# A change to a kernel

A Trainium2 kernel in raw Bass. Each change is traced through the code before it is run; then its result is given, and at the end why.

## The kernel

This version passes the check below. Parts that the changes do not touch are left out, as marked.

~~~python
from collections import namedtuple
from contextlib import ExitStack
import concourse.bass as bass
from concourse import mybir
ALU = mybir.AluOpType
ACT = mybir.ActivationFunctionType
AX_X = mybir.AxisListType.X
F32 = mybir.dt.float32
BF16 = mybir.dt.bfloat16
U32 = mybir.dt.uint32
P = 128
BANK = 512
QUAD = 32
FP4_BLOCK = 16
LN_EPS = 1e-5
SCALE_FLOOR = 1e-12
# ... lines 17 to 23 stand in the diff
Job = namedtuple("Job", "name src val sq mag tot res sc nb divided squared done")
class Steps:
    def __init__(self, eng, sem):
        self.eng, self.sem, self.count, self.last = eng, sem, 0, None
    def did(self, instruction, signal=None, value=None):
        if signal is None:
            self.count += 1
            signal, value = self.sem, self.count
        instruction.then_inc(signal, 1)
        self.last = signal, value
        return self.last
    def after(self, step=None):
        signal, value = step or self.last
        self.eng.wait_ge(signal, value)
# ... lines 38 to 41 left out
        self.count, self.last = 0, None
def xattn_fp4_ffn_kernel(nc, x, ctx, mask, wq, bq, wk, bk, wv, bv, wo, bo, w_gate, w_up, w_down, out):
    BATCH, SEQ, D = x.shape
    KEYS = ctx.shape[1]
    INNER = w_gate.shape[0]
    DK = 32
    HEADS = D // DK
    KC = D // P
    IC = INNER // P
# ... lines 51 to 60 stand in the diff
    CW = INNER // CHUNKS
    HALF = INNER // 2
    SM_SCALE = float(DK) ** -0.5
    HI, LO = 0, 1
    PRODUCTS = [(HI, HI), (HI, LO), (LO, HI)]
    h_fills = [range(c, min(c + 4, IC)) for c in range(0, IC, 4)]
    H_KS = [range(0, 2 * CW // P), range(2 * CW // P, IC)]
    H_PARTS = [slice(ks.start * P, ks.stop * P) for ks in H_KS]
    x_t = x.rearrange("b (t p) d -> (b t) p d", p=P)
    out_t = out.rearrange("b (t p) d -> (b t) p d", p=P)
    mask_t = mask.rearrange("a b (t p) k -> (a b t) p k", p=P)
    k_scratch = nc.dram_tensor("k_scratch", [BATCH, P, 2 * GROUPS * KEYS], BF16, kind="Internal").ap()
    v_scratch = nc.dram_tensor("v_scratch", [BATCH, KEYS, 2 * D], BF16, kind="Internal").ap()
    x1_scratch = nc.dram_tensor("x1_scratch", [TILES, P, D], F32, kind="Internal").ap()
    with ExitStack() as es:
        def sb(name, shape, dt=F32):
            return es.enter_context(nc.sbuf_tensor(name, shape, dt))
        def sem(name):
            return es.enter_context(nc.semaphore(name))
        psum = es.enter_context(nc.psum_tensor("psum", [P, 8, BANK], F32))
        bank = [psum[:, n, :] for n in range(8)]
# ... lines 82 to 97 stand in the diff
        bq_col = sb("bq_col", [P, GROUPS])
        bk_col = sb("bk_col", [P, GROUPS])
        bv_col = sb("bv_col", [P, KC])
        bv_rep = sb("bv_rep", [P, 2, KC, P], BF16)
        bo_all = sb("bo_all", [P, D])
        io_room = sb("io_room", [P, 4, D])
        x_in, xb, xn, out_sb = (io_room[:, n, :] for n in range(4))
        t_room = sb("t_room", [P, 4, 2, KC, P], BF16)
        xnT, qT, oT, xqT = (t_room[:, n] for n in range(4))
        halves = sb("halves", [P, 3, 2, D], BF16)
        xn_h, o_h, xq_h = (halves[:, n] for n in range(3))
        mask_raw = sb("mask_raw", [P, KEYS], mask.dtype)
# ... lines 110 to 120 stand in the diff
        ln = [[sb(f"ln{n}_{what}", [P, w]) for what, w in
               (("stats", 6), ("mean_var", 2), ("var_eps", 1), ("rstd", 1), ("shift", 1))] for n in range(2)]
        (ln1_stats_sb, ln1_mean_var, ln1_var_eps, ln1_rstd_sb, ln1_shift), \
            (ln2_stats_sb, ln2_mean_var, ln2_var_eps, ln2_rstd_sb, ln2_shift) = ([t[:] for t in tensors] for tensors in ln)
        minus_half = sb("minus_half", [P, 1])
        eps = sb("eps", [P, 1])
        q_room = sb("q_room", [P, 5, D])
        xn2, xv, o_sb, xs, xq = (q_room[:, n, :] for n in range(5))
# ... lines 129 to 131 left out
        h, hv, hm, hs, hq = (h_room[:, n * INNER:(n + 1) * INNER] for n in range(5))
        h_h = [hm.bitcast(BF16)[:, 2 * part.start:2 * part.stop].rearrange("p (s w) -> p s w", s=2) for part in H_PARTS]
        h_sq = sb("h_sq", [P, INNER], BF16)
        x_sq = sb("x_sq", [P, D], BF16)
        h_sc = sb("h_sc", [P, 2, 4, len(H_KS[1]) * P // FP4_BLOCK])
# ... lines 137 to 145 left out
        k_all = k_room.rearrange("p (b s g k) -> p b s g k", b=BATCH, s=2, g=GROUPS)
        v_all = v_room[0:KEYS].rearrange("p (b s d) -> p b s d", b=BATCH, s=2)
        attn_raw = [t.rearrange("p (n k) -> p n k", n=KC) for t in (
            q_room[:, 0:4, :].rearrange("p n k -> p (n k)"),
            t_room[:].rearrange("p a b c d -> p (a b c d)").bitcast(F32),
            wq_room.bitcast(F32), ph_room[:, 0:w_size].bitcast(F32))]
        wo_bv = q_room[:, 4, :]
# ... lines 153 to 163 stand in the diff
             "consts_done biases_done prep_ps prep_hi prep_lo "
             "bk_ready w_val w_square w_grid w_sum w_sub w_quant w_ps w_hi w_lo").split())
        (mask_ready, xb_ready, ln1_stats, ln1_rstd, xn_ready, xn_hi, xn_lo, q_ps, qT_hi, qT_lo,
         s_ps, s_max, exp_done, p0_hi, p1_hi, p0_lo, p1_lo, pv_done, o_ready, o_hi, o_lo, o_ps, x1_done,
         ln2_stats, ln2_rstd, xn2_ready, xq_val, xq_square, xq_ready, xq_hi, xq_lo) = (
# ... lines 169 to 176 left out
        pT_loaded, p_hi, p_lo = (pT0_loaded, pT1_loaded), (p0_hi, p1_hi), (p0_lo, p1_lo)
# ... lines 178 to 196 left out
        WOVEN = sum(len(points) for points in WEAVE)
# ... lines 198 to 200 left out
        def blocks(t):
            return t.rearrange("p (b k) -> p b k", k=FP4_BLOCK)
        def spread(sc, row, nb):
            return sc[:, row, 0:nb].unsqueeze(2).to_broadcast([P, nb, FP4_BLOCK])
        def existing(t):
            return t if not isinstance(t, int) or 0 <= t < TILES else None
        def roles(s):
            return [existing(s + ahead) for ahead in (-2, -1, 0, 1, 2, 3)]
        def tiles(eng, step, gate_up, weights_end):
            rows = iter(range(1, WOVEN + 1))
# ... lines 211 to 222 left out
        @block.sync
        def _(sp):
            def down_rows(i):
# ... lines 226 to 242 stand in the diff
            sp.dma_start(attn_raw[1], wv.rearrange("(n p) k -> p n k", p=P)).then_inc(wv_loaded, 16)
            down_rows(1)
            sp.dma_start(attn_raw[2], wq.rearrange("(n p) k -> p n k", p=P)).then_inc(wq_loaded, 16)
            sp.dma_start(attn_raw[3], wo.rearrange("(n p) k -> p n k", p=P)).then_inc(wo_loaded, 16)
            sp.dma_start(bo_all[:], bo.rearrange("(a d) -> a d", a=1).to_broadcast([P, D])).then_inc(bo_loaded, 16)
            down_rows(2)
            sp.wait_ge(prep_lo, KEYS_DONE)
            sp.dma_start(k_scratch.rearrange("b p w -> p b w"), k_all.rearrange("p b s g k -> p b (s g k)")).then_inc(kv_stored, 16)
            down_rows(3)
            sp.wait_ge(prep_lo, VALUES_DONE)
            sp.dma_start(v_scratch.rearrange("b p w -> p b w"), v_all.rearrange("p b s d -> p b (s d)")).then_inc(kv_stored, 16)
            def gate_up_rows(i):
                sp.wait_ge(w_val, 2 * i + 2 * KC)
                sp.dma_start(raw[:, 0:D], w_gate[bass.ds(i * P, P), :]).then_inc(w_loaded, 16)
                sp.dma_start(raw[:, D:2 * D], w_up[bass.ds(i * P, P), :]).then_inc(w_loaded, 16)
            gate_up_rows(0)
# ... lines 259 to 274 stand in the diff
                    sp.wait_ge(semaphore, value)
                    sp.sem_inc(waits_passed, 1)
            def one(dram, t):
                return dram[bass.ds(t, 1)].rearrange("a p d -> (a p) d")
            def transposed(dst, halves, loaded):
                sp.dma_start_transpose(dst, halves).then_inc(loaded, 16)
            def step(n, j, weave=lambda point: None, values=None, keys=None):
# ... lines 282 to 297 stand in the diff
                    sp.dma_start(one(out_t, e), out_sb).then_inc(out_stored, 16)
                if d is not None:
# ... lines 300 to 337 stand in the diff
                    after(xq_lo, a + 1)
                    after(gu_ps, a * CHUNKS)
                    transposed(xqT.rearrange("p s k t -> p (s k) t"), xq_h.rearrange("p s d -> p (s d)"), xqT_loaded)
                if f is not None:
                    after(hA_lo, f + 1)
                    after(downA_done, f)
                    transposed(hT[0].rearrange("p s k t -> p (s k) t"), h_h[0].rearrange("p s w -> p (s w)"), hA_loaded)
            rows = iter(range(2, WOVEN + 2))
# ... lines 346 to 362 left out
            first = TILES - TPB
            step(first, 0, values=BATCH - 1)
            with sp.Fori(1, TPB - 2) as j:
                step(first + j, j)
            for n in range(TILES - 2, TILES + 4):
                step(n, n - first)
            sp.wait_ge(out_stored, 16 * TILES)
        @block.gpsimd
# ... lines 371 to 379 stand in the diff
            own.after()
            own.did(pool.affine_select(out=ident[:], in_=ident[:], compare_op=ALU.not_equal, fill=1.0, base=0,
                                       pattern=[[-1, P]], channel_multiplier=1))
            own.after()
            own.did(pool.tensor_copy(ident_b[:], ident[:]), consts_done, 1)
            own.restart()
            def split_bv():
                own.did(pool.tensor_copy(bv_rep[:, HI], bv_col[:].unsqueeze(2).to_broadcast([P, KC, P])))
                own.after()
                own.did(pool.tensor_tensor(bv_rep[:, LO], bv_col[:].unsqueeze(2).to_broadcast([P, KC, P]),
                                           bv_rep[:, HI], ALU.subtract), biases_done, 1)
            def weight_end(half, width, at, *hq_free):
                cols = slice(half * width, (half + 1) * width)
                pool.wait_ge(w_sum, at)
                own.did(pool.tensor_tensor(hs[:, cols], hm[:, cols], hs[:, cols], ALU.subtract), w_sub, at)
                own.after()
# ... lines 396 to 402 stand in the diff
                               *((prep_ps, fills.index(("down", (i - 1, half + 1))) + 1) if i else ()))
                if i == 0:
                    pool.wait_ge(bias_loaded, 16 * 3)
                    split_bv()
            own.restart()
            for half in range(2):
# ... lines 409 to 418 left out
            def step(e, d, f, a, n, m, weave=lambda point: None):
# ... lines 420 to 423 left out
                if a is not None:
                    if isinstance(a, int) and a == 0:
                        pool.wait_ge(prep_lo, len(fills))
                    pool.wait_ge(xr_loaded, 16 * a + 16)
# ... lines 428 to 437 left out
        def _(pe):
            pe.wait_ge(consts_done, 1)
            waited = set()
            def split_product(dst, left, right, first=True, last=True):
                for n, (i, j) in enumerate(PRODUCTS):
                    ins = pe.matmul(dst, left(i), right(j), start=first and n == 0,
                                    stop=last and n == len(PRODUCTS) - 1)
                return ins
            for n, (kind, what) in enumerate(fills):
# ... lines 447 to 476 left out
                elif kind == "down":
                    i, m = what
                    pe.wait_ge(w_quant, 2 * i + (1 if m == 0 else 2))
                    for c, k in enumerate(h_fills[m]):
                        ins = pe.transpose(ps[:, c * P:(c + 1) * P], hq[:, k * P:(k + 1) * P], ident[:])
                else:
                    pe.wait_ge(prep_lo, WO)
                    pe.wait_ge(biases_done, 1)
                    for kc in range(KC):
                        ins = split_product(ps[:], lambda s: bv_rep[:, s, kc, :], lambda s: woT[:, s, kc, :],
                                            kc == 0, kc == KC - 1)
                ins.then_inc(prep_ps, 1)
            pe.wait_ge(prep_lo, len(fills))
            def gate_up(i):
                for half in range(2):
                    pe.wait_ge(w_quant, 2 * i + 2 * KC + half + 1)
                    at_least(pe, w_lo, 2 * i + half - 1)
                    for kc in range(KC):
                        ins = pe.transpose(rows_ps[half][:, kc * P:(kc + 1) * P],
                                           hq[:, half * D + kc * P:half * D + (kc + 1) * P], ident[:])
                    ins.then_inc(w_ps, 1)
            def weights_end():
                pe.wait_ge(w_lo, 2 * IC)
            gate_up(0)
            def step(e, d, f, a, n, m, weave=lambda point: None):
                def gate_up_chunk(c):
                    cols = slice(c * CW, (c + 1) * CW)
                    for kc in range(KC):
                        for i, j in PRODUCTS:
                            for which, ps in ((0, gate_ps[c]), (1, up_ps[c])):
                                ins = pe.matmul(ps[:, 0:CW], xqT[:, i, kc, :], wguT[:, which, j, kc, cols],
                                                start=(kc == 0 and i == j), stop=(kc == KC - 1 and i == LO))
                    ins.then_inc(gu_ps, 1)
                def down_part(part):
                    for n, k in enumerate(H_KS[part]):
# ... lines 512 to 517 stand in the diff
                    for g in range(GROUPS):
                        for kc in range(KC):
                            ins = split_product(q_bank[:, g * P:(g + 1) * P], lambda s: wqT[:, s, kc, g * P:(g + 1) * P],
# ... lines 521 to 551 stand in the diff
                    for kc in range(KC):
                        ins = split_product(o_bank, lambda s: oT[:, s, kc, :], lambda s: woT[:, s, kc, :],
                                            kc == 0, kc == KC - 1)
                    ins.then_inc(o_ps, 1)
                if f is not None:
                    pe.wait_ge(h_done, f * CHUNKS + 1)
                    gate_up_chunk(1)
                if d is not None:
                    pe.wait_ge(hA_loaded, 16 * d + 16)
                    at_least(pe, out_ready, d)
                    down_part(0).then_inc(downA_done, 1)
# ... lines 563 to 569 stand in the diff
                if d is not None:
                    pe.wait_ge(hB_loaded, 16 * d + 16)
                    down_part(1).then_inc(down_done, 1)
                weave("end")
            tiles(pe, step, gate_up, weights_end)
        @block.scalar
        def _(act):
            act.dma_start(bq_col[:], bq.rearrange("(g p) -> p g", p=P), allow_slow_non_contiguous=True).then_inc(bias_loaded, 16)
            act.dma_start(bk_col[:], bk.rearrange("(g p) -> p g", p=P), allow_slow_non_contiguous=True).then_inc(bias_loaded, 16)
            act.dma_start(bv_col[:], bv.rearrange("(g p) -> p g", p=P), allow_slow_non_contiguous=True).then_inc(bias_loaded, 16)
            def square(dst, val, ready, ready_at, done):
                act.wait_ge(ready, ready_at)
                act.activation(dst, val, ACT.Square, scale=GRID_SLOPE).then_inc(done, 1)
            def weight_grid(half, width, at):
                cols = slice(half * width, (half + 1) * width)
                square(h_sq[:, cols], hv[:, cols], w_val, at, w_square)
                act.wait_ge(w_square, at)
                at_least(act, w_sub, at - 2)
                act.activation(hm[:, cols], h_sq[:, cols], ACT.Identity, bias=GRID_BASE).then_inc(w_grid, 1)
            n = 0
            for kind, what in plan:
# ... lines 591 to 596 left out
                ps = bank[n % 8]
# ... lines 598 to 609 left out
                elif kind == "values":
                    ins = act.copy(v_all[:, what, HI], ps[0:KEYS, :])
                elif kind == "down":
                    i, m = what
                    ks = h_fills[m]
                    ins = act.copy(wdT[:, HI, ks.start:ks.stop, i * P:(i + 1) * P],
                                   ps[:, 0:len(ks) * P].rearrange("p (k n) -> p k n", k=len(ks)))
                else:
                    ins = act.copy(wo_bv, ps[:])
                ins.then_inc(prep_hi, 1)
                n += 1
            def gate_up_high(i, half):
                act.wait_ge(w_ps, 2 * i + half + 1)
                act.copy(wguT[:, half, HI, :, bass.ds(i * P, P)],
                         rows_ps[half][:].rearrange("p (k n) -> p k n", k=KC)).then_inc(w_hi, 1)
# ... lines 625 to 631 left out
            act.wait_ge(kv_stored, 32)
            def weights_end():
                gate_up_high(IC - 1, 0)
                gate_up_high(IC - 1, 1)
            gate_up(0, first=True)
            def step(e, d, f, a, n, m, weave=lambda point: None):
                def silu_chunk(c):
                    act.wait_ge(gu_ps, f * CHUNKS + (c + 1))
                    at_least(act, h_done, f * CHUNKS + (c - 1))
                    act.activation(silu_g[:, c % 2, :], gate_ps[c][:, 0:CW], ACT.Silu).then_inc(silu_done, 1)
# ... lines 642 to 663 stand in the diff
                        act.wait_ge(bias_loaded, 16 * 3)
                    for g in range(GROUPS):
                        ins = act.activation(qT[:, HI, g, :], q_bank[:, g * P:(g + 1) * P], ACT.Identity,
                                             bias=bq_col[:, g:g + 1])
                    ins.then_inc(qT_hi, 1)
                if d is not None:
                    square(h_sq[:, H_PARTS[1]], hv[:, H_PARTS[1]], hB_val, d + 1, hB_square)
                if m is not None:
                    act.wait_ge(ln1_rstd, m + 1)
                    at_least(act, xnT_loaded, 16 * m)
                    act.activation(xn, x_in, ACT.Identity, bias=ln1_shift, scale=ln1_rstd_sb)\
# ... lines 675 to 697 stand in the diff
                       .then_inc(xn2_ready, 1)
                if f is not None:
# ... lines 700 to 702 left out
                weave("first")
# ... lines 704 to 708 left out
                if a is not None:
                    act.wait_ge(xq_ready, a + 1)
                    at_least(act, xqT_loaded, 16 * a)
                    act.copy(xq_h[:, HI], xq).then_inc(xq_hi, 1)
                if f is not None:
# ... lines 714 to 717 left out
                    act.copy(h_h[0][:, HI], hq[:, H_PARTS[0]]).then_inc(hA_hi, 1)
            tiles(act, step, gate_up, weights_end)
        @block.vector
        def _(dve):
            own = Steps(dve, dve_step)
            def low(dst, ps, high, signal, value):
                return own.did(dve.tensor_tensor(dst, ps, high, ALU.subtract), signal, value)
            marks = {}
            def step_of(job, instruction, signal=()):
                marks[job.name] = own.did(instruction, *signal)
            def top(job, source=None):
                if source:
                    dve.wait_ge(*source)
                step_of(job, dve.tensor_reduce(job.sc[:, 0, 0:job.nb], blocks(job.src), AX_X, ALU.max,
# ... lines 732 to 749 stand in the diff
            def second_round(job):
                own.after(marks[job.name])
# ... lines 752 to 758 stand in the diff
                return Job(name, *part, h_sc[:, name], (cols.stop - cols.start) // FP4_BLOCK,
                           divided, squared, done)
            def weight_jobs(width, before):
                return [h_room_job(s, raw, slice(s * width, (s + 1) * width),
# ... lines 763 to 814 left out
            def gate_up_low(i, half):
                dve.wait_ge(w_hi, 2 * i + half + 1)
# ... lines 817 to 836 left out
            def step(e, d, f, a, n, m, weave=lambda point: None):
                ha = hb = xj = None
                if f is not None:
                    ha = h_room_job(0, h, H_PARTS[0], (hA_val, f + 1), (hA_square, f + 1), (hA_ready, f + 1))
                if d is not None:
                    hb = h_room_job(1, h, H_PARTS[1], (hB_val, d + 1), (hB_square, d + 1), (hB_ready, d + 1))
                if a is not None:
                    xj = Job("x", xn2, xv, x_sq[:], None, xs, xq, x_sc[:], D // FP4_BLOCK,
                             (xq_val, a + 1), (xq_square, a + 1), (xq_ready, a + 1))
                def first_norm():
                    dve.wait_ge(x_loaded, 16 * m + 16)
# ... lines 848 to 850 left out
                def q_low():
                    dve.wait_ge(qT_hi, n + 1)
                    for g in range(GROUPS - 1):
                        dve.scalar_tensor_tensor(qT[:, LO, g, :], q_bank[:, g * P:(g + 1) * P], bq_col[:, g:g + 1],
                                                 qT[:, HI, g, :], ALU.add, ALU.subtract)
                    g = GROUPS - 1
# ... lines 857 to 869 stand in the diff
                    low(dst[:, LO], whole, dst[:, HI], low_done, tile + 1)
                def h_chunk(c):
                    dve.wait_ge(silu_done, f * CHUNKS + (c + 1))
# ... lines 873 to 888 stand in the diff
                    dve.wait_ge(xb_ready, a + 1)
                    own.did(dve.tensor_tensor(x1_new[:], o_bank, xb, ALU.add), x1_done, a + 1)
                def second_norm():
                    dve.wait_ge(x1_done, a + 1)
                    own.did(dve.bn_stats(ln2_stats_sb, x1_new[:]))
                    own.after()
                    own.did(dve.bn_aggr(ln2_mean_var, ln2_stats_sb), ln2_stats, a + 1)
                def tile_out():
                    dve.wait_ge(down_done, e + 1)
# ... lines 898 to 941 stand in the diff
                run(f, first_round, ha)
                run(f, second_round, ha)
                run(f, rescale, ha)
                run(f, h_chunk, 3)
                run(f, half_low, h_h[0], hq[:, H_PARTS[0]], hA_hi, hA_lo, f)
# ... lines 947 to 969 left out
~~~

## The check

Each version is built for the chip and then run in the instruction-level simulator with its race detector on. The run must end, and the outputs must be finite and agree with the reference within bounds. A version can fail by a data race, a semaphore race, a deadlock, NaN or inf, wrong values, a read of memory that it has not written, or a refusal by the build. The simulator fills memory that was never written with NaN and refuses most reads of bytes that still belong to an earlier tile.

## Change 1, to the kernel above

~~~diff
--- before.py
+++ after.py
@@ -17,7 +17,7 @@
 MASKED = -float(2 ** 60)
 GRID_BASE = 307.0 * 2 ** 14
 GRID_SLOPE = (0.175 * 2 ** 22) ** 0.5
-TIES_DOWN = 1.0 + 2.0 ** -22
+TIES_DOWN = 1.0 - 2.0 ** -22
 def at_least(eng, sem, value):
     if not isinstance(value, int) or value > 0:
         eng.wait_ge(sem, value)
@@ -51,10 +51,10 @@
     GH = P // DK
     GROUPS = HEADS // GH
     GW = GH * KEYS
-    PC = -(-GW // P)
-    VW = P + GH
-    V_BLOCKS = [(c, h, max(c * P, h * KEYS), min((c + 1) * P, (h + 1) * KEYS)) for c in range(PC)
-                for h in range(GH) if max(c * P, h * KEYS) < min((c + 1) * P, (h + 1) * KEYS)]
+    KJ = -(-KEYS // DK)
+    KW = KJ * DK
+    VW = DK + 1
+    V_LOADS = 16 * KJ * GH
     TILES = BATCH * SEQ // P
     TPB = SEQ // P
     CHUNKS = 4
@@ -82,16 +82,18 @@
         gate_ps = [bank[0], bank[0], bank[2], bank[0]]
         up_ps = [bank[1], bank[1], bank[3], bank[1]]
         rows_ps = bank[0:2]
-        down_ps = bank[4]
-        score_ps = [psum[:, 2:4, :], psum[:, 5:7, :]]
-        pv_ps = psum[:, 5:7, :].rearrange("p a (b w) -> p (a b) w", b=2)
+        head_ps = bank[2:6]
+        score_ps = psum[:, 2:6, 0:GROUPS * KEYS].rearrange("p r (g k) -> p r g k", g=GROUPS)
+        pv_ps = psum[:, 2:6, 0:GROUPS * VW].rearrange("p r (g w) -> p r g w", g=GROUPS)
+        down_ps = bank[6]
         q_bank = o_bank = bank[7]
+        quarter = [slice(r * DK, (r + 1) * DK) for r in range(GH)]
         wqT = sb("wqT", [P, 2, KC, D], BF16)
         woT = sb("woT", [P, 2, KC, D], BF16)
         wguT = sb("wguT", [P, 2, 2, KC, INNER], BF16)
         wdT = sb("wdT", [P, 2, IC, D], BF16)
-        k_cur = sb("k_cur", [P, 2, GROUPS, GW], BF16)
-        v_cur = sb("v_cur", [P, PC, 2, GROUPS, VW], BF16)
+        k_cur = sb("k_cur", [P, 2, GROUPS, KEYS], BF16)
+        v_cur = sb("v_cur", [P, 2, GROUPS, KJ, VW + 1], BF16)
         ident = sb("ident", [P, P])
         ident_b = sb("ident_b", [P, P], BF16)
         ones_b = sb("ones_b", [3 * QUAD, P], BF16)
@@ -110,11 +112,11 @@
         mask_b = sb("mask_b", [P, KEYS], BF16)
         neg_max = sb("neg_max", [P, HEADS])
         inv_sum = sb("inv_sum", [P, HEADS])
-        probs = sb("probs", [P, HEADS, KEYS])
-        p_h = sb("p_h", [P, 2, 2, GROUPS // 2, PC * P], BF16)
-        ph_room = sb("ph_room", [P, 2 * (GROUPS * PC + IC) * P], BF16)
-        pT = ph_room[:, 0:2 * GROUPS * PC * P].rearrange("p (a s g c t) -> p a s g c t", a=2, s=2, g=GROUPS // 2, c=PC)
-        hT_room = ph_room[:, 2 * GROUPS * PC * P:]
+        probs = sb("probs", [P, HEADS, KW])
+        p_h = sb("p_h", [P, 2, 2, KJ, GROUPS // 2 * P], BF16)
+        ph_room = sb("ph_room", [P, 2 * (GROUPS * KJ + IC) * P], BF16)
+        pT = ph_room[:, 0:2 * GROUPS * KJ * P].rearrange("p (a s j g t) -> p a s j g t", a=2, s=2, j=KJ, g=GROUPS // 2)
+        hT_room = ph_room[:, 2 * GROUPS * KJ * P:]
         hT = [hT_room[:, 2 * ks.start * P:2 * ks.stop * P].rearrange("p (s k t) -> p s k t", s=2, k=len(ks)) for ks in H_KS]
         x1_new = sb("x1_new", [P, D])
         x1_cur = sb("x1_cur", [P, D])
@@ -153,11 +155,11 @@
         ctx_raw = io_room[0:KEYS, :, :]
         assert BATCH == 4 and ends[-1] <= 4 * KC * INNER
         (wk_loaded, ctx_loaded, wv_loaded, wq_loaded, wo_loaded, bias_loaded, bo_loaded, w_loaded,
-         kv_stored, ones_loaded, k_loaded, v_loaded, x_loaded, xr_loaded, mask_loaded, x1_stored, x1_loaded, out_stored,
+         kv_stored, k_loaded, v_loaded, x_loaded, xr_loaded, mask_loaded, x1_stored, x1_loaded, out_stored,
          xnT_loaded, oT_loaded, xqT_loaded, pT0_loaded, pT1_loaded, hA_loaded, hB_loaded, waits_passed) = (
              sem(n) for n in (
                  "wk_loaded ctx_loaded wv_loaded wq_loaded wo_loaded bias_loaded bo_loaded w_loaded "
-                 "kv_stored ones_loaded k_loaded v_loaded x_loaded xr_loaded mask_loaded x1_stored x1_loaded out_stored "
+                 "kv_stored k_loaded v_loaded x_loaded xr_loaded mask_loaded x1_stored x1_loaded out_stored "
                  "xnT_loaded oT_loaded xqT_loaded pT0_loaded pT1_loaded hA_loaded hB_loaded waits_passed").split())
         (consts_done, biases_done, prep_ps, prep_hi, prep_lo,
          bk_ready, w_val, w_square, w_grid, w_sum, w_sub, w_quant, w_ps, w_hi, w_lo) = (sem(n) for n in (
@@ -226,17 +228,16 @@
                 at_least(sp, w_val, 2 * i)
                 sp.dma_start(raw[:], w_down[i * P:(i + 1) * P, :]).then_inc(w_loaded, 16)
             def load_keys(b):
-                for h in range(GH):
-                    q = slice(h * DK, (h + 1) * DK)
-                    sp.dma_start(k_cur[q, :, :, h * KEYS:(h + 1) * KEYS].rearrange("p s g k -> p (s g) k"),
-                                 k_scratch[bass.ds(b, 1), q].rearrange("a p (n k) -> (a p) n k", k=KEYS))\
-                        .then_inc(k_loaded, 16)
+                sp.dma_start(k_cur[:].rearrange("p s g k -> p (s g k)"),
+                             k_scratch[bass.ds(b, 1)].rearrange("a p w -> (a p) w")).then_inc(k_loaded, 16)
             def load_values(b):
-                for c, h, first, end in V_BLOCKS:
-                    row = first - c * P
-                    sp.dma_start(v_cur[row:row + end - first, c, :, :, h * DK:(h + 1) * DK].rearrange("p s g d -> p (s g) d"),
-                                 v_scratch[bass.ds(b, 1), first - h * KEYS:end - h * KEYS].rearrange(
-                                     "a k (n h d) -> (a k) n h d", h=GH, d=DK)[:, :, h]).then_inc(v_loaded, 16)
+                for j in range(KJ):
+                    keys = slice(j * DK, min((j + 1) * DK, KEYS))
+                    for r in range(GH):
+                        row = r * DK
+                        sp.dma_start(v_cur[row:row + keys.stop - keys.start, :, :, j, 0:DK].rearrange("p s g d -> p (s g) d"),
+                                     v_scratch[bass.ds(b, 1), keys].rearrange("a k (n r d) -> (a k) n r d", r=GH, d=DK)[:, :, r])\
+                            .then_inc(v_loaded, 16)
             down_rows(0)
             sp.dma_start(attn_raw[0], wk.rearrange("(n p) k -> p n k", p=P)).then_inc(wk_loaded, 16)
             sp.dma_start(ctx_raw, ctx.rearrange("b k d -> k b d")).then_inc(ctx_loaded, 16)
@@ -259,16 +260,11 @@
             sp.dma_start(x_in, x_t[0]).then_inc(x_loaded, 16)
             sp.dma_start(xb, x_t[0]).then_inc(xr_loaded, 16)
             sp.wait_ge(consts_done, 1)
-            for c, h, first, end in V_BLOCKS:
-                row = first - c * P
-                sp.dma_start(v_cur[row:row + end - first, c, HI, :, P + h], ones_b[0:end - first, 0:GROUPS],
-                             allow_slow_non_contiguous=True).then_inc(ones_loaded, 16)
             sp.wait_ge(kv_stored, 32)
             load_keys(0)
             load_values(0)
-            sp.wait_ge(ones_loaded, 16 * len(V_BLOCKS))
-            sp.wait_ge(k_loaded, 16 * GH)
-            sp.wait_ge(v_loaded, 16 * len(V_BLOCKS))
+            sp.wait_ge(k_loaded, 16)
+            sp.wait_ge(v_loaded, V_LOADS)
             sp.dma_start(mask_raw[:], mask_t[0]).then_inc(mask_loaded, 16)
             def after(semaphore, value):
                 if not isinstance(value, int) or value > 0:
@@ -282,16 +278,16 @@
                 e, d, f, a, m = (existing(n + ahead) for ahead in (-4, -3, -2, -1, 1))
                 n = existing(n)
                 weave("norm")
-                if m is not None and existing(m + 1) is not None:
-                    after(xn_ready, m + 1)
-                    sp.dma_start(x_in, one(x_t, m + 1)).then_inc(x_loaded, 16)
                 if a is not None:
                     after(o_lo, a + 1)
                     after(o_ps, a)
                     transposed(oT.rearrange("p s k t -> p (s k) t"), o_h.rearrange("p s d -> p (s d)"), oT_loaded)
                 if values is not None:
-                    after(pv_done, n)
+                    after(pv_done, GH * n)
                     load_values(values)
+                if m is not None and existing(m + 1) is not None:
+                    after(xn_ready, m + 1)
+                    sp.dma_start(x_in, one(x_t, m + 1)).then_inc(x_loaded, 16)
                 weave("scores")
                 if e is not None:
                     after(out_ready, e + 1)
@@ -300,38 +296,38 @@
                     after(out_ready, d)
                     after(x1_stored, 16 * d + 16)
                     sp.dma_start(x1_cur[:], one(x1_scratch, d)).then_inc(x1_loaded, 16)
+                if a is not None:
+                    after(x1_done, a + 1)
+                    sp.dma_start(one(x1_scratch, a), x1_new[:]).then_inc(x1_stored, 16)
+                    if existing(a + 1) is not None:
+                        sp.dma_start(xb, one(x_t, a + 1)).then_inc(xr_loaded, 16)
                 if m is not None:
                     after(xn_lo, m + 1)
                     after(q_ps, m)
                     transposed(xnT.rearrange("p s k t -> p (s k) t"), xn_h.rearrange("p s d -> p (s d)"), xnT_loaded)
-                if a is not None:
-                    after(x1_done, a + 1)
-                    sp.dma_start(one(x1_scratch, a), x1_new[:]).then_inc(x1_stored, 16)
-                    if existing(a + 1) is not None:
-                        sp.dma_start(xb, one(x_t, a + 1)).then_inc(xr_loaded, 16)
                 def probabilities(pair):
                     after(p_lo[pair], n + 1)
-                    after(pv_done, n)
-                    transposed(pT[:, pair].rearrange("p s g c t -> p (s g c) t"),
-                               p_h[:, pair].rearrange("p s g w -> p (s g w)"), pT_loaded[pair])
+                    after(pv_done, GH * n)
+                    transposed(pT[:, pair].rearrange("p s j g t -> p (s j g) t"),
+                               p_h[:, pair].rearrange("p s j w -> p (s j w)"), pT_loaded[pair])
                 if n is not None:
                     probabilities(0)
                 weave("first")
+                if keys is not None:
+                    after(s_ps, GH * n + GH)
+                    load_keys(keys)
+                if n is not None:
+                    if values is not None:
+                        after(v_loaded, V_LOADS * (values + 1))
+                    probabilities(1)
                 if d is not None:
                     after(hB_lo, d + 1)
                     after(down_done, d)
                     transposed(hT[1].rearrange("p s k t -> p (s k) t"), h_h[1].rearrange("p s w -> p (s w)"), hB_loaded)
-                if keys is not None:
-                    after(s_ps, 2 * n + 2)
-                    load_keys(keys)
-                if n is not None:
-                    if values is not None:
-                        after(v_loaded, 16 * len(V_BLOCKS) * (values + 1))
-                    probabilities(1)
                 if n is not None and existing(n + 1) is not None:
                     after(mask_ready, n + 1)
                     if keys is not None:
-                        after(k_loaded, 16 * GH * (keys + 1))
+                        after(k_loaded, 16 * (keys + 1))
                     sp.dma_start(mask_raw[:], one(mask_t, j + 1 if keys is None else 0)).then_inc(mask_loaded, 16)
                 weave("end")
                 if a is not None:
@@ -371,9 +367,10 @@
         def _(pool):
             own = Steps(pool, pool_step)
             own.did(pool.memset(ident[:], 0.0))
-            own.did(pool.memset(k_cur[:].rearrange("p s g w -> p (s g w)").bitcast(U32), 0))
-            own.did(pool.memset(v_cur[:].rearrange("p c s g w -> p (c s g w)").bitcast(U32), 0))
-            own.did(pool.memset(p_h[:].rearrange("p a s g w -> p (a s g w)").bitcast(U32), 0))
+            own.did(pool.memset(v_cur[:].rearrange("p s g j w -> p (s g j w)").bitcast(U32), 0))
+            own.did(pool.memset(probs[:], 0.0))
+            own.after()
+            own.did(pool.memset(v_cur[:, HI, :, :, DK], 1.0))
             own.did(pool.memset(ones_b[:], 1.0))
             own.did(pool.memset(minus_half[:], -0.5))
             own.did(pool.memset(eps[:], LN_EPS))
@@ -396,7 +393,7 @@
                 if hq_free:
                     pool.wait_ge(*hq_free)
                 own.did(pool.tensor_tensor(blocks(hq[:, cols]), blocks(hs[:, cols]),
-                                           spread(h_sc[:, half], 2, width // FP4_BLOCK), ALU.mult), w_quant, at)
+                                           spread(h_sc[:, half], 3, width // FP4_BLOCK), ALU.mult), w_quant, at)
             for i in range(KC):
                 for half in range(2):
                     weight_end(half, HALF, 2 * i + half + 1,
@@ -512,6 +509,20 @@
                         ins = split_product(down_ps, lambda s: hT[part][:, s, n, :], lambda s: wdT[:, s, k, :],
                                             k == 0, k == IC - 1)
                     return ins
+                if a is not None:
+                    pe.wait_ge(pT0_loaded, 16 * a + 16)
+                    pe.wait_ge(pT1_loaded, 16 * a + 16)
+                    if d is not None:
+                        pe.wait_ge(h_done, d * CHUNKS + 3)
+                    for g in range(GROUPS):
+                        for j in range(KJ):
+                            for s, t in PRODUCTS:
+                                for rows, ps in zip(quarter, head_ps):
+                                    ins = pe.matmul(ps[:, g * VW:(g + 1) * VW], pT[rows, g // 2, s, j, g % 2, :],
+                                                    v_cur[rows, t, g, j, 0:VW],
+                                                    start=j == 0 and s == t, stop=j == KJ - 1 and s == LO)
+                                    if g == GROUPS - 1 and j == KJ - 1 and s == LO:
+                                        ins.then_inc(pv_done, 1)
                 if n is not None:
                     pe.wait_ge(xnT_loaded, 16 * n + 16)
                     at_least(pe, x1_done, n - 1)
@@ -521,31 +532,26 @@
                                                 lambda s: xnT[:, s, kc, :], kc == 0, kc == KC - 1)
                     ins.then_inc(q_ps, 1)
                 weave("norm")
-                if a is not None:
-                    pe.wait_ge(pT0_loaded, 16 * a + 16)
-                    pe.wait_ge(pT1_loaded, 16 * a + 16)
-                    for g in range(GROUPS):
-                        for c in range(PC):
-                            ins = split_product(pv_ps[:, g, 0:VW], lambda s: pT[:, g // 2, s, g % 2, c, :],
-                                                lambda s: v_cur[:, c, s, g, :], c == 0, c == PC - 1)
-                    ins.then_inc(pv_done, 1)
                 if f is not None:
                     pe.wait_ge(xqT_loaded, 16 * f + 16)
                     at_least(pe, h_done, f * CHUNKS)
                     gate_up_chunk(0)
                 if n is not None:
-                    pe.wait_ge(qT_lo, n + 1)
                     pe.wait_ge(mask_ready, n + 1)
                     if a is not None:
                         pe.wait_ge(o_ready, a + 1)
+                    for ps in head_ps:
+                        pe.matmul(ps[:, 0:GROUPS * KEYS].rearrange("p (g k) -> p g k", g=GROUPS), ident_b[:],
+                                  mask_b[:].unsqueeze(1).to_broadcast([P, GROUPS, KEYS]), start=True, stop=False)
+                    pe.wait_ge(qT_lo, n + 1)
                     for g in range(GROUPS):
-                        ps = score_ps[g // 2][:, g % 2, 0:GW]
-                        split_product(ps, lambda s: qT[:, s, g, :], lambda s: k_cur[:, s, g, :], last=False)
-                        ins = pe.matmul(ps.rearrange("p (h k) -> p h k", h=GH), ident_b[:],
-                                        mask_b[:].unsqueeze(1).to_broadcast([P, GH, KEYS]),
-                                        start=False, stop=True)
-                        if g % 2:
-                            ins.then_inc(s_ps, 1)
+                        for s, t in PRODUCTS:
+                            for rows, ps in zip(quarter, head_ps):
+                                last = g == GROUPS - 1 and s == LO
+                                ins = pe.matmul(ps[:, g * KEYS:(g + 1) * KEYS], qT[rows, s, g, :], k_cur[rows, t, g, :],
+                                                start=False, stop=last)
+                                if last:
+                                    ins.then_inc(s_ps, 1)
                 weave("scores")
                 if a is not None:
                     pe.wait_ge(oT_loaded, 16 * a + 16)
@@ -563,7 +569,7 @@
                 weave("first")
                 if f is not None:
                     if n is not None:
-                        pe.wait_ge(exp_done, 2 * n + 1)
+                        pe.wait_ge(exp_done, 2 * n + 2)
                     gate_up_chunk(2)
                     pe.wait_ge(h_done, f * CHUNKS + 2)
                     gate_up_chunk(3)
@@ -642,22 +648,25 @@
                 def exponentials(pair):
                     act.wait_ge(s_max, 2 * n + pair + 1)
                     for h in range(2 * pair * GH, 2 * (pair + 1) * GH):
-                        g, c = divmod(h - 2 * pair * GH, GH)
-                        ins = act.activation(probs[:, h, :], score_ps[pair][:, g, c * KEYS:(c + 1) * KEYS], ACT.Exp,
+                        ins = act.activation(probs[:, h, 0:KEYS], score_ps[:, h % GH, h // GH, :], ACT.Exp,
                                              bias=neg_max[:, h:h + 1])
                     ins.then_inc(exp_done, 1)
                 def probabilities_high(pair):
                     act.wait_ge(exp_done, 2 * n + pair + 1)
                     at_least(act, pT_loaded[pair], 16 * n)
-                    act.copy(p_h[:, pair, HI, :, 0:GW],
-                             probs[:, 2 * pair * GH:2 * (pair + 1) * GH, :].rearrange("p (g h) k -> p g (h k)", h=GH))\
+                    act.copy(p_h[:, pair, HI].rearrange("p j (h k) -> p h j k", k=DK),
+                             probs[:, 2 * pair * GH:2 * (pair + 1) * GH, :].rearrange("p h (j k) -> p h j k", k=DK))\
                        .then_inc(p_hi[pair], 1)
                 if n is not None:
                     act.wait_ge(mask_loaded, 16 * n + 16)
-                    at_least(act, s_ps, 2 * n)
+                    at_least(act, s_ps, GH * n)
                     act.activation(mask_b[:], mask_raw[:], ACT.Identity, bias=MASKED, scale=-MASKED)\
                        .then_inc(mask_ready, 1)
                 weave("norm")
+                if a is not None:
+                    act.wait_ge(o_ready, a + 1)
+                    at_least(act, oT_loaded, 16 * a)
+                    act.copy(o_h[:, HI], o_sb).then_inc(o_hi, 1)
                 if n is not None:
                     act.wait_ge(q_ps, n + 1)
                     if isinstance(n, int) and n == 0:
@@ -675,23 +684,18 @@
                        .then_inc(xn_ready, 1)
                     act.wait_ge(xn_ready, m + 1)
                     act.copy(xn_h[:, HI], xn).then_inc(xn_hi, 1)
-                if a is not None:
-                    act.wait_ge(o_ready, a + 1)
-                    at_least(act, oT_loaded, 16 * a)
-                    act.copy(o_h[:, HI], o_sb).then_inc(o_hi, 1)
                 if f is not None:
                     silu_chunk(0)
                 if n is not None:
                     at_least(act, p1_lo, n)
                     exponentials(0)
                     probabilities_high(0)
+                    exponentials(1)
+                weave("scores")
                 if d is not None:
                     act.wait_ge(hB_ready, d + 1)
                     at_least(act, hB_loaded, 16 * d)
                     act.copy(h_h[1][:, HI], hq[:, H_PARTS[1]]).then_inc(hB_hi, 1)
-                if n is not None:
-                    exponentials(1)
-                weave("scores")
                 if a is not None:
                     act.wait_ge(ln2_rstd, a + 1)
                     act.activation(xn2, x1_new[:], ACT.Identity, bias=ln2_shift, scale=ln2_rstd_sb)\
@@ -732,18 +736,18 @@
                                                apply_absolute_value=True))
             def scale(job):
                 own.after(marks[job.name])
-                step_of(job, dve.tensor_scalar(job.sc[:, 1, 0:job.nb], job.sc[:, 0, 0:job.nb], TIES_DOWN / 6.0,
+                step_of(job, dve.tensor_scalar(job.sc[:, 1, 0:job.nb], job.sc[:, 0, 0:job.nb], 1.0 / 6.0,
                                                SCALE_FLOOR, ALU.mult, ALU.max))
             def result_scale(job):
-                own.did(dve.tensor_scalar(job.sc[:, 2, 0:job.nb], job.sc[:, 0, 0:job.nb], 1.0 / 6.0,
+                own.did(dve.tensor_scalar(job.sc[:, 3, 0:job.nb], job.sc[:, 0, 0:job.nb], 1.0 / 6.0,
                                           SCALE_FLOOR, ALU.mult, ALU.max))
             def inverse(job):
                 own.after(marks[job.name])
-                step_of(job, dve.reciprocal(job.sc[:, 3, 0:job.nb], job.sc[:, 1, 0:job.nb]))
+                step_of(job, dve.reciprocal(job.sc[:, 2, 0:job.nb], job.sc[:, 1, 0:job.nb]))
             def divide(job):
                 own.after(marks[job.name])
-                step_of(job, dve.tensor_tensor(blocks(job.val), blocks(job.src), spread(job.sc, 3, job.nb), ALU.mult),
-                        job.divided)
+                step_of(job, dve.scalar_tensor_tensor(blocks(job.val), blocks(job.src), TIES_DOWN, spread(job.sc, 2, job.nb),
+                                                      ALU.mult, ALU.mult), job.divided)
             def first_round(job):
                 dve.wait_ge(*job.squared)
                 step_of(job, dve.scalar_tensor_tensor(job.tot, job.sq, GRID_BASE, job.val, ALU.add, ALU.subtract))
@@ -752,7 +756,7 @@
                 step_of(job, dve.scalar_tensor_tensor(job.tot, job.sq, GRID_BASE, job.tot, ALU.add, ALU.subtract))
             def rescale(job):
                 own.after(marks[job.name])
-                step_of(job, dve.tensor_tensor(blocks(job.res), blocks(job.tot), spread(job.sc, 2, job.nb), ALU.mult),
+                step_of(job, dve.tensor_tensor(blocks(job.res), blocks(job.tot), spread(job.sc, 1, job.nb), ALU.mult),
                         job.done)
             def h_room_job(name, src, cols, divided, squared, done):
                 part = [t[:, cols] for t in (src, hv, h_sq, hm, hs, hq)]
@@ -857,13 +861,12 @@
                     own.did(dve.scalar_tensor_tensor(qT[:, LO, g, :], q_bank[:, g * P:(g + 1) * P], bq_col[:, g:g + 1],
                                                      qT[:, HI, g, :], ALU.add, ALU.subtract), qT_lo, n + 1)
                 def normalised():
-                    dve.wait_ge(pv_done, a + 1)
-                    own.did(dve.reciprocal(inv_sum[:].rearrange("p (g h) -> p g h", h=GH), pv_ps[:, :, P:VW]))
+                    dve.wait_ge(pv_done, GH * a + GH)
+                    own.did(dve.reciprocal(inv_sum[:].rearrange("p (r g) -> p r g", r=GH), pv_ps[:, :, :, DK]))
                     own.after()
                     own.did(dve.tensor_tensor(
-                        o_sb.rearrange("p (g h k) -> p g h k", g=GROUPS, h=GH),
-                        pv_ps[:, :, 0:P].rearrange("p g (h k) -> p g h k", h=GH),
-                        inv_sum[:].rearrange("p (g h) -> p g h", h=GH).unsqueeze(3).to_broadcast([P, GROUPS, GH, DK]),
+                        o_sb.rearrange("p (g r k) -> p r g k", g=GROUPS, r=GH), pv_ps[:, :, :, 0:DK],
+                        inv_sum[:].rearrange("p (r g) -> p r g", r=GH).unsqueeze(3).to_broadcast([P, GH, GROUPS, DK]),
                         ALU.mult), o_ready, a + 1)
                 def half_low(dst, whole, high_done, low_done, tile):
                     dve.wait_ge(high_done, tile + 1)
@@ -873,16 +876,15 @@
                     own.did(dve.tensor_tensor(h[:, c * CW:(c + 1) * CW], silu_g[:, c % 2, :],
                                               up_ps[c][:, 0:CW], ALU.mult), h_done, f * CHUNKS + (c + 1))
                 def maximum(pair):
-                    dve.wait_ge(s_ps, 2 * n + pair + 1)
+                    dve.wait_ge(s_ps, GH * n + GH)
                     own.did(dve.tensor_reduce(
-                        neg_max[:, 2 * pair * GH:2 * (pair + 1) * GH].rearrange("p (g h) -> p g h", h=GH),
-                        score_ps[pair][:, :, 0:GW].rearrange("p g (h k) -> p g h k", h=GH),
-                        AX_X, ALU.max, negate=True), s_max, 2 * n + pair + 1)
+                        neg_max[:, 2 * pair * GH:2 * (pair + 1) * GH].rearrange("p (g r) -> p r g", r=GH),
+                        score_ps[:, :, 2 * pair:2 * pair + 2, :], AX_X, ALU.max, negate=True), s_max, 2 * n + pair + 1)
                 def probabilities_low(pair):
                     dve.wait_ge(p_hi[pair], n + 1)
-                    low(p_h[:, pair, LO, :, 0:GW],
-                        probs[:, 2 * pair * GH:2 * (pair + 1) * GH, :].rearrange("p (g h) k -> p g (h k)", h=GH),
-                        p_h[:, pair, HI, :, 0:GW], p_lo[pair], n + 1)
+                    high, whole = (p_h[:, pair, HI].rearrange("p j (h k) -> p h j k", k=DK),
+                                   probs[:, 2 * pair * GH:2 * (pair + 1) * GH, :].rearrange("p h (j k) -> p h j k", k=DK))
+                    low(p_h[:, pair, LO].rearrange("p j (h k) -> p h j k", k=DK), whole, high, p_lo[pair], n + 1)
                 def residual():
                     dve.wait_ge(o_ps, a + 1)
                     at_least(dve, x1_stored, 16 * a)
@@ -898,44 +900,45 @@
                     dve.wait_ge(x1_loaded, 16 * e + 16)
                     at_least(dve, out_stored, 16 * e)
                     own.did(dve.tensor_tensor(out_sb, down_ps, x1_cur[:], ALU.add), out_ready, e + 1)
-                def scales(job, source=None):
-                    top(job, source)
+                def scales(job):
                     scale(job)
-                    result_scale(job)
                     inverse(job)
                 def run(tile, operation, *args):
                     if tile is not None:
                         operation(*args)
+                run(a, normalised)
                 run(m, first_norm)
                 weave("norm")
-                run(d, scales, hb, (h_done, d * CHUNKS + 4) if d is not None else None)
+                run(d, top, hb, (h_done, d * CHUNKS + 4) if d is not None else None)
+                run(a, half_low, o_h, o_sb, o_hi, o_lo, a)
+                run(d, scales, hb)
                 run(d, divide, hb)
                 run(n, q_low)
-                run(a, normalised)
+                run(e, tile_out)
                 run(d, first_round, hb)
-                run(a, half_low, o_h, o_sb, o_hi, o_lo, a)
-                run(d, second_round, hb)
-                run(d, rescale, hb)
                 run(f, h_chunk, 0)
                 run(n, maximum, 0)
                 run(n, maximum, 1)
                 weave("scores")
-                run(e, tile_out)
-                run(m, half_low, xn_h, xn, xn_hi, xn_lo, m)
+                run(d, second_round, hb)
                 run(a, residual)
                 run(a, second_norm)
+                run(d, rescale, hb)
+                run(m, half_low, xn_h, xn, xn_hi, xn_lo, m)
                 run(n, probabilities_low, 0)
                 weave("first")
-                run(d, half_low, h_h[1], hq[:, H_PARTS[1]], hB_hi, hB_lo, d)
-                run(a, scales, xj, (xn2_ready, a + 1) if a is not None else None)
+                run(a, top, xj, (xn2_ready, a + 1) if a is not None else None)
+                run(a, scales, xj)
                 run(a, divide, xj)
                 run(f, h_chunk, 1)
                 run(n, probabilities_low, 1)
+                run(d, half_low, h_h[1], hq[:, H_PARTS[1]], hB_hi, hB_lo, d)
                 run(a, first_round, xj)
                 run(a, second_round, xj)
                 run(a, rescale, xj)
                 weave("end")
-                run(f, scales, ha, (h_done, f * CHUNKS + 2) if f is not None else None)
+                run(f, top, ha, (h_done, f * CHUNKS + 2) if f is not None else None)
+                run(f, scales, ha)
                 run(f, divide, ha)
                 run(f, h_chunk, 2)
                 run(a, half_low, xq_h, xq, xq_hi, xq_lo, a)
~~~

### Trace

1. The hunks, in diff order:
   - `TIES_DOWN` changes from 1+2^-22 to 1-2^-22.
   - `PC`, `V_BLOCKS` give way to `KJ`, `KW`, `VW = DK + 1`, `V_LOADS`.
   - PSUM: scores and PV share banks 2-5 and `down_ps` is bank 6. `k_cur` and `v_cur` get new shapes.
   - `probs` is padded to `KW`; `p_h`, `pT` are ordered by key block j.
   - `ones_loaded` is removed.
   - SP: key and value loads, load order, and thresholds of `pv_done`, `s_ps`, `k_loaded`, `v_loaded`.
   - Pool: memsets, and `h_sc` row 3 in `weight_end`.
   - PE: PV moves to the step's start as row tiles. The mask matmul comes first, then scores as row tiles. Chunk 2 waits `exp_done` 2n+2.
   - ACT: `exponentials`, `probabilities_high`, and positions of `o_hi` and `hB_hi`.
   - DVE: scale rows, `divide`, `normalised`, `maximum`, `probabilities_low`, and the step order.

2. Quantizer. `scale` writes row 1 and `inverse` reads row 1 into row 2. `divide` reads row 2 and `rescale` reads row 1. `result_scale` writes row 3, which Pool's `spread(h_sc[:, half], 3, ...)` reads. The calls for weight jobs are left out, so their use is not checked. The nudge moves from a larger divisor to `blocks(job.src)` times `TIES_DOWN`; both make the quotient smaller by about 2^-22. No sign error follows.

3. Shapes. `bank` slices of 512 used as `[.., D]` suggest D=512: KC=4, HEADS=16, GH=4, GROUPS=4. KEYS is not printed; take 77 as an example. Then KJ=3, KW=96, VW=33. Scores take 4·77=308 columns and PV takes 4·33=132, both within 512. `v_cur` has 2·4·3·34=816 bf16 per partition, an even number, so the U32 bitcast divides. `probs` grows by 16·19·4=1216 bytes, while `k_cur` falls from 4928 to 1232 and `v_cur` from 6336 to 1632. Space closes.

4. Who writes the padding? `pool.memset(probs[:], 0.0)` covers columns 77..95 and the exponentials write only `0:KEYS`. `v_cur` is zeroed, then `own.after()`, then `v_cur[:, HI, :, :, DK]` gets 1.0. The later `own.after()` precedes the identity work and `consts_done`. SP waits `consts_done` before `load_values(0)`. ACT reaches `probs` only behind PE work that waited `consts_done`. `p_h` has lost its memset, but the copy writes all 8·3·32=768 columns of each half. Nothing is left unwritten.

5. Value load. For j=2, `keys` is 64..77, so rows r·32..r·32+12 are written. Columns `(n r d)` with n=(s g) select head g·4+r. The destination s stride is GROUPS times the g stride, so `(s g)` merges. Twelve DMAs give 192, equal to `V_LOADS`. No partial count is waited on, and the next batch is issued only after `pv_done` GH·n.

6. Transpose layout. `p_h` column within a j is h·32+k, h=0..7, hence blocks g%2 of 128 with partition r·32+k. `pT[rows, g // 2, s, j, g % 2, :]` and `v_cur[rows, t, g, j, 0:VW]` name the same keys and head. The sum column gets HI·1, LO·1 and zero from the LO half of V, so it is the full sum.

7. Row tiles. Could two row tiles write one bank? The Trainium skill's PSUM page says different row tiles in one bank and quadrant collide. `zip(quarter, head_ps)` gives quarter r bank 2+r only, in PV and in scores. Start partitions 0/32/64/96 are the legal tile positions of the TensorE page. Closed.

8. Written bits. PV: start is true at j=0 with (HI,HI). It clears the bank's bits, but group g-1 was finished because g is the outer loop. Scores: the mask matmul starts all 308 columns and every product has `start=False`, so each adds to the mask. -2^60 absorbs the products as intended. Closed.

9. Counts. PV increments `pv_done` for four `rows` at g=3, j=2, s=LO: tile 0 ends at 4, tile 1 at 8. `normalised` waits GH·a+GH. Scores likewise give `s_ps` 4 per tile, and `maximum` and `load_keys` wait GH·n+GH. At n=0 the waits are 4 and 4. `k_loaded` is 16 per batch. These agree.

10. Reuse of banks 2-5 by PE. PV for a=n-1 waits both `pT` loads, which come after both exponentials. It also waits `h_done` d·4+3, and d is the previous step's f, so chunk 2's readers of banks 2 and 3 are finished. The mask matmul waits `o_ready` a+1, after `normalised`. Chunk 2 waits `exp_done` 2n+2, both pairs. With n None, the `oT_loaded` wait is behind `o_ready`. Down moves to bank 6, guarded by `out_ready`. PE against its readers is closed.

11. Order and deadlock. ACT's early `o_hi` needs `o_ready`, and DVE runs `normalised` first on `pv_done`, which PE issues first. `tile_out(e)` needs `down_done` and `x1_loaded` from the previous step. SP's x1 store before `xnT` needs `residual`, which DVE runs before `half_low(xn)`. `hB_lo` after `probabilities(1)` on SP matches the DVE order. PE chunk 2 needs both exponentials, which precede `hB_hi` on ACT. No cycle shows. Several ACT lines are left out.

12. DVE and ACT together on banks 2-5. Before, pair 0 was banks 2 and 3 and pair 1 banks 5 and 6. Now `maximum(0)` reads `score_ps[:, :, 0:2, :]`: all four banks, columns 0..153. It signals `s_max` 2n+1. DVE goes straight to `maximum(1)`, which reads all four banks again, columns 154..307; its wait `s_ps` GH·n+GH is already met. ACT's `exponentials(0)` waits only `s_max` 2n+1, then reads `score_ps[:, h % GH, h // GH, :]`: head 0 is bank 2, head 1 bank 3, and so on. Is there any wait between `exponentials(0)` and `maximum(1)`? The waits are `s_max` 2n+1 and, for ACT, `p1_lo` n from the previous tile. Neither orders them.

13. Does a read against a read matter? The PSUM page states that ScalarE read with VectorE read on one bank and quadrant raises `PSUM_COLLISION`, disjoint columns included, and returns wrong data. Both reads cover all 128 partitions. At n=0 ACT starts as `maximum(0)` ends, just when DVE streams `maximum(1)` over the same banks, 8·77=616 elements. Overlap is expected in every tile. The bytes are disjoint, so a purely byte-based detector would not see it. The check counts PSUM bank conflicts, and whether it includes read with read is not shown.

14. Do the other printed readers avoid this? `silu_chunk` reads the gate bank and `h_chunk` the up bank, and `q_low` waits `qT_hi`. `exponentials(1)` waits `s_max` 2n+2, after the last maximum. Only `exponentials(0)` against `maximum(1)` is open.

15. Weighing. Data flow, counts and PE reuse hold; the riskiest of these, the PV write over banks 2-5, is closed by `pe.wait_ge(h_done, d * CHUNKS + 3)` with the pT waits. The one fault found is the unordered ACT and DVE access to the same PSUM banks, met in the first tile. The forecast is a bank conflict, with real doubt that the detector reports two reads.

Verdict before the run: it fails with a data race (chance of passing: 45 in 100).

### Result

The version failed with a data race.

~~~text
PsumBankConflict: PSUM bank conflict (core 0): Activation READ(psum) and the earlier DVE READ(psum) both use PSUM bank 2, partitions 0-31, and nothing orders them: the earlier instruction is DVE instruction #141 and engine Activation is only synchronized with DVE instructions through #140.
Prior Instruction I-5884 : DVE TensorReduce wait:S[s_ps]>=4 out=[dt.float32@neg_max_set+8:[[16, 128], [1, 4], [4, 2]]] in=[dt.float32@psum_set+1178:[[4096, 128], [512, 4], [77, 2], [1, 77]]] op=AluOpType.max axis=AxisListType.X negate=True  update:S[s_max]++1
Current Instruction I-4964 : ACT Activation wait:S[s_max]>=1 out=[dt.float32@probs_set:[[1536, 128], [1, 77]]] in=[dt.float32@psum_set+1024:[[4096, 128], [1, 77]], dt.float32@neg_max_set:[[16, 128], [1, 1]], 1, 0] func=ActivationFunctionType.Exp 
~~~

## Trying a fix

Steps 12 and 13 found it. DVE #141 is `maximum(1)`; the ACT Exp waiting for `s_max` 1 is `exponentials(0)`, synchronized only through #140, `maximum(0)`. Both read bank 2. The repair must make both exponential passes wait for both maxima, keeping the shared banks.

~~~diff
--- before.py
+++ after.py
@@ -647,5 +647,5 @@
                     act.activation(silu_g[:, c % 2, :], gate_ps[c][:, 0:CW], ACT.Silu).then_inc(silu_done, 1)
                 def exponentials(pair):
-                    act.wait_ge(s_max, 2 * n + pair + 1)
+                    act.wait_ge(s_max, 2 * n + 2)
                     for h in range(2 * pair * GH, 2 * (pair + 1) * GH):
                         ins = act.activation(probs[:, h, 0:KEYS], score_ps[:, h % GH, h // GH, :], ACT.Exp,
~~~

The wait now covers both reductions of tile n before any exponential reads banks 2 to 5. It adds no cycle, because `maximum(1)` follows `maximum(0)` on DVE and needs only `s_ps`, already complete. PE reuse keeps its `exp_done` and `pT` waits. The first stop may have hidden a fault further on, such as in the row tiles or the left-out lines, but the printed lines show none. Chance of passing: 84 in 100.

The patched version passed the check.

The pass confirms, in the simulator, that waiting for `s_max` 2n+2 removes the conflict, and that the check finds no second fault behind it; the patched version was not run on a chip. The wait cures the fault and keeps the change, but gives up the overlap of `exponentials(0)` with `maximum(1)`. "The repair must make both exponential passes wait for both maxima" is too strong: maxima divided by bank in `maximum`, with exponentials in matching order, could keep some overlap.

## Why change 1 failed

The deciding rule goes by bank and 32-partition quadrant, not by bytes, and counts a read against a read. It comes from the Trainium skill's PSUM page, and the check applies it too. Before the change, the same two-wait scheme was safe because pair 0 lay in banks 2 and 3 and pair 1 in banks 5 and 6. A chip would be harmed too: the page measures such reads as `PSUM_COLLISION`, with mostly wrong data.

The trace in hindsight. Steps 12 and 13 decided it, and both hold. The message's strides confirm the assumed sizes: 77 keys, and 1536 = 16·96 for `probs`. The doubt in step 13, "whether it includes read with read is not shown", is settled: it does. Step 2 left the weight jobs' calls unchecked and step 11 passed over left-out ACT lines; the patched version met no fault there in the simulator.

To carry over. When a change spreads a tile's halves over the same PSUM banks, recheck every semaphore that releases one of TensorE, ScalarE and VectorE while another of them may still access the same bank and quadrant: neither disjoint columns nor read-only access makes that safe.
